# A change to a kernel

A Trainium2 kernel in Tile for eight cores. Each change is traced through the code before it is run; then its result is given, and at the end why.

## The inputs

From the reference program:

~~~python
kernel_name = 'mk_adj_preln_d4_adj_r2_0ffb12'
~~~

The reference program's inputs, by name, type and shape, before any split over the cores:

~~~text
x: bfloat16 [8, 2048, 128]
adj: bfloat16 [2048, 2048]
L0_gnn_W: bfloat16 [128, 128]
L1_gnn_W: bfloat16 [128, 128]
L1_gnn_a: bfloat16 [256, 1]
L2_gnn_Wg0: bfloat16 [128, 128]
L2_gnn_bg0: bfloat16 [128]
L2_gnn_Wg1: bfloat16 [128, 128]
L2_gnn_bg1: bfloat16 [128]
L2_gnn_Wih: bfloat16 [4, 512, 128]
L2_gnn_Whh: bfloat16 [4, 512, 128]
L2_gnn_bih: bfloat16 [4, 512]
L2_gnn_bhh: bfloat16 [4, 512]
L3_gnn_W1: bfloat16 [256, 128]
L3_gnn_b1: bfloat16 [256]
L3_gnn_g1: bfloat16 [256]
L3_gnn_be1: bfloat16 [256]
L3_gnn_W2: bfloat16 [128, 256]
L3_gnn_b2: bfloat16 [128]
L3_gnn_g2: bfloat16 [128]
L3_gnn_be2: bfloat16 [128]
~~~

## The kernel

This version passes the check below.

~~~python
import concourse.bass as bass
from concourse import masks, mybir
from concourse.libnrt import PhysicalAddress, get_dma_mask_from_physical, logical_to_physical_core_id
BF = mybir.dt.bfloat16
F32 = mybir.dt.float32
ALU = mybir.AluOpType
ACT = mybir.ActivationFunctionType
AX = mybir.AxisListType.X
GRP = [list(range(8))]
EPS = 1e-5
def input_shard_spec():
    return {"x": (("core_a", "core_b", "hbm"), None, None)}
def kernel(tc, ins, outs):
    nc = tc.nc
    V, S_, G_, PE, SY = nc.vector, nc.scalar, nc.gpsimd, nc.tensor, nc.sync
    out = outs[0]
    adj = ins["adj"]
    pid = nc.sync.partition_id()
    with (
        tc.sbuf_pool(name="const", bufs=1) as C,
        tc.sbuf_pool(name="work", bufs=1) as W,
        tc.psum_pool(name="ps", bufs=1) as PS,
    ):
        E1 = tc.sbuf_pool(name="early", bufs=1)
        X = E1.__enter__()
        class Ring:
            def __init__(self, banks):
                self.b, self.i = banks, 0
            def __call__(self, shape, dt, name="rb"):
                k = self.b[self.i % len(self.b)]
                self.i += 1
                return PS.tile(shape, dt, name=name, tag=f"b{k}")
        def bank(i, shape=(128, 512), dt=F32, name="bk"):
            return PS.tile(list(shape), dt, name=name, tag=f"b{i}")
        idn = C.tile([128, 128], BF, name="idn")
        masks.make_identity(nc, idn[:])
        ones = C.tile([128, 128], BF, name="ones")
        V.memset(ones[:], 1.0)
        zeros = C.tile([128, 512], BF, name="zeros")
        V.memset(zeros[:], 0.0)
        mhalf = C.tile([128, 16], F32, name="mhalf")
        V.memset(mhalf[:], -0.5)
        def zstart(ps_ap):
            PE.matmul(ps_ap, lhsT=zeros[:, 0:128], rhs=zeros[:, 0:ps_ap.shape[-1]], start=True, stop=False, skip_group_check=True)
        def after(a, b):
            tc.add_manual_dep(a.ins, b.ins.name, mybir.DependencyInfo(mybir.DependencyClass.NoSync, mybir.DependencyReason.DATA), reason="issue order")
        def throttle(a, b):
            tc.add_manual_dep(a.ins, b.ins.name, mybir.DependencyInfo(mybir.DependencyClass.Sync, mybir.DependencyReason.DATA), reason="few loads in flight")
        SM = X.tile([128, 16, 2048], BF, name="SM")
        AT = C.tile([128, 16, 2048], BF, name="AT")
        xin = X.tile([128, 16, 129], BF, name="xin", tag="xin")
        off = pid * 256
        asl, acol = [], []
        for t in range(2):
            a = X.tile([128, 2048], BF, name=f"asl{t}", tag="pt", bufs=2)
            SY.dma_start(out=a[:], in_=adj[bass.ds(off + t * 128, 128), :])
            asl.append(a)
        for t in range(2):
            a = X.tile([128, 8, 256], BF, name=f"acol{t}", tag="ptp", bufs=2)
            SY.dma_start(out=a[:], in_=adj[t * 1024:(t + 1) * 1024, bass.ds(off, 256)].rearrange("(t p) m -> p t m", p=128))
            acol.append(a)
        w0 = C.tile([128, 128], BF, name="w0")
        w1e = C.tile([128, 130], BF, name="w1e")
        wg0 = C.tile([128, 128], BF, name="wg0")
        wg1 = C.tile([128, 128], BF, name="wg1")
        l3w1 = W.tile([128, 2, 128], BF, name="l3w1")
        l3w2 = W.tile([128, 2, 128], BF, name="l3w2")
        rows = W.tile([64, 128], BF, name="rows")
        V.memset(rows[:], 0.0)
        bgr = C.tile([1, 2, 128], BF, name="bgr")
        bg0b = C.tile([128, 128], BF, name="bg0b")
        dgb = C.tile([128, 16, 1], BF, name="dgb")
        rowlist = [("L1_gnn_a", 2), ("L2_gnn_bg0", 1), ("L2_gnn_bg1", 1), ("L3_gnn_g1", 2), ("L3_gnn_be1", 2),
                   ("L3_gnn_g2", 1), ("L3_gnn_be2", 1), ("L2_gnn_bih", 16), ("L2_gnn_bhh", 16)]
        rpos, r = {}, 0
        small = [(w1e[:, 0:128], ins["L1_gnn_W"][:, :])]
        for nm, n in rowlist:
            src = ins[nm]
            src = src.rearrange("a b -> (a b)") if len(src.shape) == 2 else src[:]
            small.append((rows[r:r + n, :], src.rearrange("(r c) -> r c", c=128)))
            rpos[nm] = r
            r += n
        small += [
            (l3w1[:], ins["L3_gnn_W1"].rearrange("(b q) d -> q b d", q=128)),
            (l3w2[:], ins["L3_gnn_W2"].rearrange("q (b h) -> q b h", b=2)),
            (wg0[:], ins["L2_gnn_Wg0"][:, :]), (wg1[:], ins["L2_gnn_Wg1"][:, :]),
            (bg0b[:], ins["L2_gnn_bg0"][:].unsqueeze(0).to_broadcast([128, 128])),
            (bgr[:, 1, :], ins["L2_gnn_bg1"][:].unsqueeze(0)),
            (dgb[:], bass.AP(adj.tensor if hasattr(adj, "tensor") else adj, 0, [[2049, 128], [2049 * 128, 16], [1, 1]]))]
        S_.dma_start(out=xin[:, :, 0:128], in_=ins["x"][0].rearrange("(t p) f -> p t f", p=128))
        S_.dma_start(out=w0[:], in_=ins["L0_gnn_W"][:, :])
        fly = []
        for k in range(16):
            d = SY.dma_start(out=SM[:, k, :], in_=adj[k * 128:(k + 1) * 128, :])
            if 3 <= k < 9:
                throttle(d, fly[k - 3])
            fly.append(d)
            if k >= 8:
                for d, s in small[(k - 8) * 2:(k - 8) * 2 + 2]:
                    SY.dma_start(out=d, in_=s)
        for d, s in small[16:]:
            SY.dma_start(out=d, in_=s)
        tp = Ring([4, 5, 6, 7])
        dpk = W.tile([128, 2, 4], F32, name="dpk")
        for t in range(2):
            rj = W.tile([128, 2048], BF, name="rj", tag="h")
            S_.activation(rj[:], asl[t][:], ACT.Copy, accum_out=dpk[:, t, 2:3])
        pcs = bank(0, [128, 2], name="pcs")
        for t in range(2):
            for j in range(16):
                PE.matmul(pcs[:, t:t + 1], lhsT=acol[j // 8][:, j % 8, t * 128:(t + 1) * 128], rhs=ones[:, 0:1], start=(j == 0), stop=(j == 15), skip_group_check=True)
        V.tensor_copy(dpk[:, :, 3], pcs[:])
        for t in range(2):
            for hf in range(2):
                p = tp([128, 1024], BF)
                for j in range(8):
                    PE.transpose(p[:, j * 128:(j + 1) * 128], acol[hf][:, j, t * 128:(t + 1) * 128], idn[:])
                ssl = W.tile([128, 1024], BF, name="ssl", tag="zc", bufs=3)
                V.tensor_tensor(ssl[:], p[:], asl[t][:, hf * 1024:(hf + 1) * 1024], ALU.add)
                S_.activation(ssl[:], ssl[:], ACT.Relu, accum_out=dpk[:, t, hf:hf + 1])
        ds = W.tile([128, 2], F32, name="ds")
        e0 = W.tile([128, 2], F32, name="e0")
        pk = W.tile([128, 2, 3], F32, name="pk")
        V.tensor_copy(pk[:, :, 1:3], dpk[:, :, 2:4])
        V.tensor_tensor(ds[:], dpk[:, :, 0], dpk[:, :, 1], ALU.add)
        V.tensor_scalar(e0[:], ds[:], 0.0, 2.0, ALU.is_equal, ALU.mult)
        V.scalar_tensor_tensor(ds[:], ds[:], 1.0, e0[:], ALU.mult, ALU.add)
        V.tensor_scalar(ds[:], ds[:], 0.5, None, ALU.mult)
        G_.tensor_tensor(pk[:, :, 0], ds[:], mhalf[:, 0:2], ALU.pow)
        dd = W.tile([128, 16, 3], F32, name="dd")
        with tc.collective(replica_groups=GRP, shared_outs=[dd[:]], sems=1) as cc:
            (recv,) = cc.sems
            n = cc.remote_dma_broadcast_einops(dd[:].rearrange("p (r t) k -> p r (t k)", r=8), pk[:].rearrange("p t k -> p (t k)"), remote_sem=recv, repeat="R p f -> S p R f")
            got_dd = cc.wait_inc(recv, n, acquire=[dd[:]])
        q = C.tile([128, 16], F32, name="q")
        iq = C.tile([128, 16], F32, name="iq")
        nhq = C.tile([128, 16], F32, name="nhq")
        V.tensor_copy(q[:], dd[:, :, 0])
        V.reciprocal(iq[:], q[:])
        V.tensor_scalar(nhq[:], q[:], -0.5, None, ALU.mult)
        xt = C.tile([128, 16, 128], F32, name="xt")
        def ln_stats(src, ts, rs=None):
            nt = len(ts)
            st = W.tile([128, 4, 6], F32, name="st", tag="st", bufs=2)
            mv = W.tile([128, 4, 2], F32, name="mv", tag="mv", bufs=4)
            if rs is None:
                rs = W.tile([128, 4], F32, name="rs", tag="rs", bufs=4)
            for u, t in enumerate(ts):
                V.bn_stats(st[:, u, :], src[:, t, :])
                V.bn_aggr(mv[:, u, :], st[:, u, :])
            V.tensor_scalar(rs[:, 0:nt], mv[:, 0:nt, 1], EPS, None, ALU.add)
            G_.tensor_tensor(rs[:, 0:nt], rs[:, 0:nt], mhalf[:, 0:nt], ALU.pow)
            return mv, rs
        def ln_nb(mv, rs, nt):
            nb = W.tile([128, 4], F32, name="nb", tag="nb", bufs=4)
            V.tensor_scalar(nb[:, 0:nt], mv[:, 0:nt, 0], -1.0, None, ALU.mult)
            G_.tensor_tensor(nb[:, 0:nt], nb[:, 0:nt], rs[:, 0:nt], ALU.mult)
            return nb
        C4 = [list(range(c * 4, c * 4 + 4)) for c in range(4)]
        h = W.tile([128, 16, 128], BF, name="h", tag="h")
        hw = W.tile([128, 16, 129], BF, name="hw", tag="hb")
        rs0 = W.tile([128, 16], F32, name="rs0")
        xb = Ring([1, 2, 3])
        for c in range(4):
            mv, rs = ln_stats(xin[:, :, 0:128], C4[c], rs0[:, c * 4:c * 4 + 4])
            p = xb([128, 512], BF)
            for u, t in enumerate(C4[c]):
                V.tensor_scalar(h[:, t, :], xin[:, t, 0:128], mv[:, u, 0:1], 0.0, ALU.subtract, ALU.max)
                PE.transpose(p[:, u * 128:(u + 1) * 128], h[:, t, :], idn[:])
            hT = W.tile([128, 512], BF, name="hT", tag="zc", bufs=3)
            V.tensor_copy(hT[:], p[:])
            p = xb([128, 4, 128], F32)
            for u, t in enumerate(C4[c]):
                PE.matmul(p[:, u, :], lhsT=hT[:, u * 128:(u + 1) * 128], rhs=w0[:], start=True, stop=True)
            S_.activation(hw[:, c * 4:c * 4 + 4, 0:128], p[:], ACT.Copy)
        hq = W.tile([128, 16, 128], BF, name="hq", tag="h")
        hd = X.tile([128, 16, 128], BF, name="hd", tag="Gr")
        V.tensor_tensor(nhq[:], nhq[:], rs0[:], ALU.mult)
        V.tensor_tensor(iq[:], iq[:], rs0[:], ALU.mult)
        for t in range(16):
            V.tensor_scalar(hq[:, t, :], hw[:, t, 0:128], nhq[:, t:t + 1], None, ALU.mult)
        acc = [bank(i, name="acc") for i in range(4)]
        for c in range(4):
            zstart(acc[c][:])
        def r3(ap):
            return ap.rearrange("p (j c) -> p j c", c=128)
        def mask_step(k):
            kc = slice(k * 128, (k + 1) * 128)
            V.tensor_scalar(SM[:, 0:k + 1, kc], AT[:, 0:k + 1, kc], 0.0, None, ALU.not_equal)
            if k:
                V.tensor_scalar(SM[:, k, 0:k * 128], AT[:, k, 0:k * 128], 0.0, None, ALU.not_equal)
        cols = C.tile([128, 64], F32, name="cols")
        colsb = C.tile([128, 2], BF, name="colsb")
        w1T = C.tile([128, 256], BF, name="w1T")
        w2T = C.tile([128, 2, 128], BF, name="w2T")
        wT = W.tile([128, 128], BF, name="wT")
        lb = C.tile([128, 16], F32, name="lb")
        wa1 = W.tile([128, 1], F32, name="wa1")
        wa1b = C.tile([128, 128], BF, name="wa1b")
        def weight_prep():
            p = tp([128, 1024], BF)
            for j in range(2):
                PE.transpose(p[:, j * 128:(j + 1) * 128], l3w1[:, j, :], idn[:])
                PE.transpose(p[:, 256 + j * 128:256 + (j + 1) * 128], l3w2[:, j, :], idn[:])
            PE.transpose(p[:, 512:640], w1e[:, 0:128], idn[:])
            PE.transpose(p[:, 640:704], rows[:], idn[0:64, 0:64])
            V.tensor_copy(wT[:], p[:, 512:640])
            V.tensor_copy(cols[:], p[:, 640:704])
            V.tensor_copy(colsb[:], p[:, 640:642])
            V.tensor_copy(w1T[:], p[:, 0:256])
            V.tensor_copy(w2T[:], p[:, 256:512].rearrange("p (b c) -> p b c", b=2))
            a0, a1 = rpos["L2_gnn_bih"], rpos["L2_gnn_bhh"]
            V.tensor_tensor(lb[:], cols[:, a0:a0 + 16], cols[:, a1:a1 + 16], ALU.add)
            p = tp([128, 2], F32)
            PE.matmul(p[:], lhsT=wT[:], rhs=colsb[:], start=True, stop=True)
            V.tensor_copy(w1e[:, 128:129], p[:, 1:2])
            V.tensor_copy(w1e[:, 129:130], p[:, 0:1])
            V.tensor_copy(wa1[:], p[:, 0:1])
            V.tensor_scalar(wa1b[:], ones[:], wa1[:, 0:1], None, ALU.mult)
        POOLK = (2, 3, 4, 5, 6, 7, 8, 9, 10, 11, 12, 13)
        def row_part(k):
            sv = SM[:, k, 0:k * 128]
            V.tensor_scalar(sv, sv, 0.0, None, ALU.max)
            for j in range(k):
                PE.matmul(acc[j // 4][:, (j % 4) * 128:(j % 4) * 128 + 128], lhsT=SM[:, k, j * 128:(j + 1) * 128], rhs=hq[:, k, :], start=False, stop=False, skip_group_check=True)
        for k in range(16):
            kc = slice(k * 128, (k + 1) * 128)
            for hf in range(2):
                p = tp([128, 1024], BF)
                for j in range(8):
                    jj = hf * 8 + j
                    PE.transpose(p[:, j * 128:(j + 1) * 128], SM[:, k, jj * 128:(jj + 1) * 128], idn[:])
                S_.activation(AT[:, hf * 8:hf * 8 + 8, kc], r3(p[:]), ACT.Copy)
                n = min(8, k + 1 - hf * 8)
                if n > 0:
                    sv = SM[:, hf * 8:hf * 8 + n, kc]
                    V.tensor_tensor(sv, r3(p[:, 0:n * 128]), sv, ALU.add)
                    V.tensor_scalar(sv, sv, 0.0, None, ALU.max)
            ak = acc[k // 4][:, (k % 4) * 128:(k % 4) * 128 + 128]
            if k:
                sv = SM[:, k, 0:k * 128]
                ti = (G_ if k in POOLK else V).tensor_tensor(sv, sv, AT[:, k, 0:k * 128], ALU.add)
                if k == POOLK[0]:
                    after(ti, got_dd)
            if k > 1:
                row_part(k - 1)
            for j in range(k + 1):
                PE.matmul(ak, lhsT=SM[:, j, kc], rhs=hq[:, j, :], start=False, stop=False, skip_group_check=True)
            if k == 15:
                row_part(15)
            if k >= 5:
                mask_step(k - 5)
            if 6 <= k < 10:
                c = k - 6
                for t in C4[c]:
                    S_.activation(hd[:, t, :], hw[:, t, 0:128], ACT.Copy, scale=iq[:, t:t + 1])
                PE.matmul(acc[c][:], lhsT=idn[:], rhs=hd[:, c * 4:c * 4 + 4, :], start=False, stop=False, skip_group_check=True)
            if k == 11:
                weight_prep()
        x2 = C.tile([128, 16, 128], F32, name="x2")
        h = W.tile([128, 16, 128], BF, name="h", tag="h")
        Gr = X.tile([128, 2048], BF, name="Gr", tag="Gr")
        JORD = [0, 1, 2, 3, 4, 5, 6, 7, 8, 9, 10, 11, 12, 13, 14, 15]
        ATILES = (1, 5, 9)
        PTILES = (2, 6, 10, 14)
        whf = X.tile([128, len(ATILES), 129], BF, name="whf")
        s12 = W.tile([128, 16, 2], F32, name="s12")
        E2 = W.tile([128, 16], F32, name="E2")
        T2 = W.tile([128, 16], F32, name="T2")
        NT2 = W.tile([128, 16], F32, name="NT2")
        F2 = W.tile([128, 16], F32, name="F2")
        tpb = Ring([4, 5, 6, 7])
        lnv = {}
        def stage_a(c):
            r0 = W.tile([128, 4, 128], BF, name="r0", tag="r0", bufs=2)
            for u in range(4):
                t = c * 4 + u
                S_.activation(r0[:, u, :], acc[c][:, u * 128:(u + 1) * 128], ACT.Relu, scale=q[:, t:t + 1])
            (V if c == 0 else G_).tensor_tensor(xt[:, c * 4:c * 4 + 4, :], xin[:, c * 4:c * 4 + 4, 0:128], r0[:], ALU.add)
            mv, rs = ln_stats(xt, C4[c])
            lnv[c] = (mv, rs, ln_nb(mv, rs, 4))
        def stage_b(c):
            mv, rs, nb = lnv[c]
            p = tpb([128, 512], BF)
            for u, t in enumerate(C4[c]):
                if u % 2:
                    V.tensor_scalar(h[:, t, :], xt[:, t, :], mv[:, u, 0:1], rs[:, u:u + 1], ALU.subtract, ALU.mult)
                else:
                    S_.activation(h[:, t, :], xt[:, t, :], ACT.Relu, scale=rs[:, u:u + 1], bias=nb[:, u:u + 1])
                PE.transpose(p[:, u * 128:(u + 1) * 128], h[:, t, :], idn[:])
            hT = W.tile([128, 512], BF, name="hT", tag="zc", bufs=3)
            V.tensor_scalar(hT[:], p[:], 0.0, None, ALU.max)
            p = tpb([128, 512], F32)
            PE.matmul(p[:], lhsT=wa1b[:], rhs=hT[:], start=True, stop=True)
            S_.activation(Gr[:, c * 512:(c + 1) * 512], p[:], ACT.Exp, scale=0.8)
            pw = []
            for v in range(2):
                p = tpb([128, 2, 256], F32)
                pw.append(p)
                cv = slice(c * 4 + v * 2, c * 4 + v * 2 + 2)
                for u in range(2):
                    w = v * 2 + u
                    PE.matmul(p[:, u, 0:130], lhsT=hT[:, w * 128:(w + 1) * 128], rhs=w1e[:], start=True, stop=True)
                S_.activation(E2[:, cv], p[:, :, 128], ACT.Exp)
                S_.activation(T2[:, cv], p[:, :, 128], ACT.Exp, scale=-0.8)
                S_.activation(F2[:, cv], p[:, :, 128], ACT.Exp, scale=0.2)
            c4 = slice(c * 4, c * 4 + 4)
            V.tensor_copy(whx[:, c4, 128], E2[:, c4])
            for v in range(2):
                t0 = c * 4 + v * 2
                V.tensor_tensor(whx[:, t0:t0 + 2, 0:128], pw[v][:, :, 0:128], E2[:, t0:t0 + 2].unsqueeze(2).to_broadcast([128, 2, 128]), ALU.mult)
                for u in range(2):
                    t = t0 + u
                    if t in ATILES:
                        i = ATILES.index(t)
                        S_.activation(whf[:, i, 0:128], pw[v][:, u, 0:128], ACT.Copy, scale=F2[:, t:t + 1])
                        V.tensor_copy(whf[:, i, 128:129], F2[:, t:t + 1])
                V.tensor_copy(s12[:, t0:t0 + 2, :], pw[v][:, :, 128:130])
            V.tensor_scalar(NT2[:, c4], T2[:, c4], -1.0, None, ALU.mult)
        stage_a(0)
        mask_step(11)
        stage_a(1)
        whx = W.tile([128, 16, 129], BF, name="whx", tag="hb")
        stage_b(0)
        stage_a(2)
        mask_step(12)
        stage_b(1)
        stage_a(3)
        mask_step(13)
        stage_b(2)
        mask_step(14)
        stage_b(3)
        mask_step(15)
        att = [bank(i, [128, 387], name="att") for i in range(6)]
        aview = [att[t // 3][:, (t % 3) * 129:(t % 3) * 129 + 129] for t in range(16)]
        for b in range(6):
            zstart(att[b][:])
        pts = {}
        def prep(j):
            kind = "a" if j in ATILES else "p" if j in PTILES else "d"
            pt = X.tile([128, 2048], BF, name="pt" + kind, tag={"a": "pta", "p": "ptp", "d": "pt"}[kind], bufs=2)
            if kind == "a":
                S_.activation(pt[:], Gr[:], ACT.Relu, bias=NT2[:, j:j + 1])
            else:
                V.tensor_scalar(pt[:], Gr[:], T2[:, j:j + 1], None, ALU.max)
            if kind == "p":
                G_.tensor_tensor(pt[:], pt[:], SM[:, j, :], ALU.mult)
            pts[j] = pt
        def finish_(j):
            pt = pts.pop(j)
            if j in ATILES:
                for t in range(16):
                    PE.matmul(aview[t], lhsT=SM[:, j, t * 128:(t + 1) * 128], rhs=whf[:, ATILES.index(j), :], start=False, stop=False, skip_group_check=True)
            if j not in PTILES:
                V.tensor_tensor(pt[:], pt[:], SM[:, j, :], ALU.mult)
            for t in range(16):
                PE.matmul(aview[t], lhsT=pt[:, t * 128:(t + 1) * 128], rhs=whx[:, j, :], start=False, stop=False, skip_group_check=True)
        order = [j for j in range(16)]
        early = [j for j in order if j in PTILES or j in ATILES]
        dts = [j for j in order if j not in early]
        prep(PTILES[0])
        prep(ATILES[0])
        done_p = done_a = 1
        for j in order:
            if j in dts:
                prep(j)
            if j in ATILES and done_a < len(ATILES):
                prep(ATILES[done_a])
                done_a += 1
            if j == PTILES[done_p - 1] - 1 and done_p < len(PTILES):
                prep(PTILES[done_p])
                done_p += 1
            finish_(j)
        dinv = C.tile([128, 16], F32, name="dinv")
        V.tensor_tensor(dinv[:], dd[:, :, 1], dd[:, :, 2], ALU.add)
        V.scalar_tensor_tensor(dinv[:], dinv[:], 1.0, dgb[:, :, 0], ALU.add, ALU.subtract)
        G_.tensor_tensor(dinv[:], dinv[:], mhalf[:], ALU.pow)
        rd = W.tile([128, 16], F32, name="rd")
        for b in range(6):
            n = min(3, 16 - b * 3)
            V.reciprocal(rd[:, b * 3:b * 3 + n], att[b][:].rearrange("p (t k) -> p t k", k=129)[:, 0:n, 128])
            for u in range(n):
                t = b * 3 + u
                if u == 2:
                    S_.activation(x2[:, t, :], aview[t][:, 0:128], ACT.Copy, scale=rd[:, t:t + 1])
                    G_.tensor_tensor(x2[:, t, :], x2[:, t, :], xt[:, t, :], ALU.add)
                else:
                    V.scalar_tensor_tensor(x2[:, t, :], aview[t][:, 0:128], rd[:, t:t + 1], xt[:, t, :], ALU.mult, ALU.add)
        E1.__exit__(None, None, None)
        E2_ = tc.sbuf_pool(name="late", bufs=1, reuse_waits="tile")
        L = E2_.__enter__()
        AB = [6, 7, 0, 1]
        rg = Ring([2, 3, 4, 5])
        rsb = W.tile([128, 16], BF, name="rsb")
        dinvb = W.tile([128, 16], BF, name="dinvb")
        rsB = L.tile([128, 2048], BF, name="rsB")
        dinvB = L.tile([128, 2048], BF, name="dinvB")
        V.tensor_copy(rsb[:], dd[:, :, 1])
        V.tensor_copy(dinvb[:], dinv[:])
        h = W.tile([128, 16, 128], BF, name="h", tag="h")
        for c in range(4):
            mv, rs = ln_stats(x2, C4[c])
            nb = ln_nb(mv, rs, 4)
            for u, t in enumerate(C4[c]):
                if u % 2:
                    V.tensor_scalar(h[:, t, :], x2[:, t, :], mv[:, u, 0:1], rs[:, u:u + 1], ALU.subtract, ALU.mult)
                    V.tensor_scalar(h[:, t, :], h[:, t, :], 0.0, None, ALU.max)
                else:
                    S_.activation(h[:, t, :], x2[:, t, :], ACT.Relu, scale=rs[:, u:u + 1], bias=nb[:, u:u + 1])
        wihT = L.tile([128, 2048], BF, name="wihT")
        whhT = L.tile([128, 2048], BF, name="whhT")
        wraw = []
        for nm in ("L2_gnn_Wih", "L2_gnn_Whh"):
            src = L.tile([128, 16, 128], BF, name="wraw", tag="wraw", bufs=2)
            SY.dma_start(out=src[:], in_=ins[nm].rearrange("p (g q) h -> q (p g) h", q=128))
            wraw.append(src)
        def lstm_w(i, hf):
            p = rg([128, 1024], BF)
            for j in range(8):
                PE.transpose(p[:, j * 128:(j + 1) * 128], wraw[i][:, hf * 8 + j, :], idn[:])
            S_.activation((wihT, whhT)[i][:, hf * 1024:(hf + 1) * 1024], p[:], ACT.Copy)
        def row_bc(dst, src, c, ring=rg):
            p = ring([128, 512], F32)
            for u in range(4):
                t = c * 4 + u
                PE.matmul(p[:, u * 128:(u + 1) * 128], lhsT=src[:, t:t + 1].to_broadcast([128, 128]), rhs=idn[:], start=True, stop=True)
            S_.activation(dst[:, c * 512:(c + 1) * 512], p[:], ACT.Copy)
        acc = [bank(i, name="acc") for i in AB]
        for m in range(16):
            for c in range(4):
                PE.matmul(acc[c][:], lhsT=h[:, m, :], rhs=AT[:, m, c * 512:(c + 1) * 512], start=(m == 0), stop=(m == 15))
            if 4 <= m < 8:
                row_bc(rsB, rsb, m - 4)
            if 8 <= m < 12:
                lstm_w((m - 8) // 2, m % 2)
            if m >= 12:
                row_bc(dinvB, dinvb, m - 12)
        h1 = W.tile([128, 16, 128], BF, name="h1", tag="hb")
        for c in range(4):
            ag = W.tile([128, 512], BF, name="ag", tag="zc" if c % 2 else "r0", bufs=2 + c % 2)
            (S_.activation(ag[:], acc[c][:], ACT.Copy) if c % 2 == 0 else V.tensor_copy(ag[:], acc[c][:]))
            p = rg([128, 4, 128], F32)
            c4 = slice(c * 4, c * 4 + 4)
            for u in range(4):
                t = c * 4 + u
                PE.matmul(p[:, u, :], lhsT=ag[:, u * 128:(u + 1) * 128], rhs=wg0[:], start=True, stop=(c % 2 == 0))
                if c % 2:
                    PE.matmul(p[:, u, :], lhsT=rsB[0:1, t * 128:(t + 1) * 128], rhs=bg0b[0:1, :], start=False, stop=True)
                else:
                    V.scalar_tensor_tensor(h1[:, t, :], bg0b[:], dd[:, t, 1:2], p[:, u, :], ALU.mult, ALU.add)
            if c % 2:
                S_.activation(h1[:, c4, :], p[:], ACT.Relu)
            else:
                V.tensor_scalar(h1[:, c4, :], h1[:, c4, :], 0.0, None, ALU.max)
        hl = L.tile([128, 2048], BF, name="hl")
        LB = [2, 4, 5, 4]
        lacc, lag = {}, {}
        def l2b_mm(c, m0, m1):
            if m0 == 0:
                lacc[c] = bank(LB[c], name="acc")
            for m in range(m0, m1):
                PE.matmul(lacc[c][:], lhsT=h1[:, m, :], rhs=AT[:, m, c * 512:(c + 1) * 512], start=(m == 0), stop=(m == 15))
            if m1 == 16:
                lag[c] = W.tile([128, 512], BF, name="ag", tag="zc", bufs=3)
                V.tensor_copy(lag[c][:], lacc[c][:])
        def l2b_fin(c):
            cs = slice(c * 512, (c + 1) * 512)
            p = bank(LB[c], name="pm")
            PE.matmul(p[:], lhsT=wg1[:], rhs=lag[c][:], start=True, stop=False)
            PE.matmul(p[:], lhsT=bgr[:, 1, :], rhs=rsB[0:1, cs], start=False, stop=True)
            V.tensor_scalar(hl[:, cs], p[:], 0.0, None, ALU.max)
        rings = [Ring([6, 7, 0]), Ring([1, 2, 3]), Ring([4, 5])]
        def chain(parts, ci):
            for pp, lo, hi in parts:
                nw = (hi - lo) // pp
                hv = hl[:, lo:lo + nw * pp].rearrange("p (w s) -> p w s", s=pp)
                cst = hprev = None
                pre = {}
                def xmm(gi, s):
                    p = rings[ci]([128, 512], F32, name="lp")
                    wsl = slice((pp - 1) * 512 + gi * 128, (pp - 1) * 512 + gi * 128 + 128)
                    PE.matmul(p[:, 0:nw], lhsT=wihT[:, wsl], rhs=hv[:, :, s], start=True, stop=(s == 0))
                    pre[gi] = (p, wsl)
                for s in range(pp):
                    g = {}
                    for gi in ((0, 2, 3) if s == 0 else (0, 2, 1, 3)):
                        if gi not in pre:
                            xmm(gi, s)
                        p, wsl = pre.pop(gi)
                        if s:
                            PE.matmul(p[:, 0:nw], lhsT=whhT[:, wsl], rhs=hprev[:, 0:nw], start=False, stop=True)
                        gt = L.tile([128, 512], BF, name=f"g{gi}", tag=f"g{gi}{ci}", bufs=2)
                        S_.activation(gt[:, 0:nw], p[:, 0:nw], ACT.Tanh if gi == 2 else ACT.Sigmoid,
                                      bias=lb[:, (pp - 1) * 4 + gi:(pp - 1) * 4 + gi + 1])
                        g[gi] = gt
                    cn = L.tile([128, 512], BF, name="cn", tag=f"cn{ci}", bufs=3)
                    V.tensor_tensor(cn[:, 0:nw], g[0][:, 0:nw], g[2][:, 0:nw], ALU.mult)
                    if s:
                        V.tensor_tensor(cst[:, 0:nw], cst[:, 0:nw], g[1][:, 0:nw], ALU.mult)
                        V.tensor_tensor(cn[:, 0:nw], cn[:, 0:nw], cst[:, 0:nw], ALU.add)
                    cst = cn
                    yield
                    th = L.tile([128, 512], BF, name="th", tag=f"th{ci}", bufs=2)
                    S_.activation(th[:, 0:nw], cn[:, 0:nw], ACT.Tanh)
                    if s == pp - 1:
                        V.tensor_tensor(hv[:, :, s], th[:, 0:nw], g[3][:, 0:nw], ALU.mult)
                    else:
                        hprev = L.tile([128, 512], BF, name="hp", tag=f"hp{ci}", bufs=2)
                        V.tensor_tensor(hprev[:, 0:nw], th[:, 0:nw], g[3][:, 0:nw], ALU.mult)
                        for gi in (0, 2, 1, 3)[:len(rings[ci].b)]:
                            xmm(gi, s + 1)
                    yield
        chains = [
            chain([(1, 0, 512), (1, 512, 768), (2, 0, 768), (3, 0, 768), (4, 0, 768)], 0),
            chain([(1, 768, 1024), (1, 1024, 1536), (2, 768, 1536), (3, 768, 1536), (4, 768, 1536)], 1),
            chain([(1, 1536, 2048), (2, 1536, 2048), (3, 1536, 2046), (4, 1536, 2048)], 2),
        ]
        phases = [22, 22, 20]
        def go(*cs):
            for c in cs:
                if phases[c]:
                    phases[c] -= 1
                    next(chains[c])
        h3 = W.tile([128, 16, 128], BF, name="h", tag="h")
        a3, lnx = {}, {}
        groups = [[0, 1, 2], [3, 4, 5], [6, 7, 8], [9, 10, 11], [12, 13], [14, 15]]
        xr = Ring([1])
        xe = Ring([1, 3])
        def x3a(gi):
            ts = groups[gi]
            nt = len(ts)
            p = (xr if gi < 4 else xe)([128, 512], BF)
            for u, t in enumerate(ts):
                PE.transpose(p[:, u * 128:(u + 1) * 128], hl[:, t * 128:(t + 1) * 128], idn[:])
            tsl = slice(ts[0], ts[-1] + 1)
            V.tensor_tensor(x2[:, tsl, :], x2[:, tsl, :], p[:, 0:nt * 128].rearrange("p (u f) -> p u f", f=128), ALU.add)
            mv, rs = ln_stats(x2, ts)
            G_.tensor_tensor(rs[:, 0:nt], rs[:, 0:nt], dinv[:, tsl], ALU.mult)
            lnx[gi] = (mv, rs, ln_nb(mv, rs, nt) if gi >= 4 else None)
        def x3h(gi):
            mv, rs, nb = lnx[gi]
            for u, t in enumerate(groups[gi]):
                if gi < 4 or u == 1:
                    V.tensor_scalar(h3[:, t, :], x2[:, t, :], mv[:, u, 0:1], rs[:, u:u + 1], ALU.subtract, ALU.mult)
                else:
                    S_.activation(h3[:, t, :], x2[:, t, :], ACT.Relu, scale=rs[:, u:u + 1], bias=nb[:, u:u + 1])
            for u, t in enumerate(groups[gi]):
                if gi < 4 or u == 1:
                    V.tensor_scalar(h3[:, t, :], h3[:, t, :], 0.0, None, ALU.max)
        def x3mm(ms, cl):
            for c in cl:
                if c not in a3:
                    a3[c] = bank((6, 7, 0, 2)[c], name="acc")
            for m in ms:
                for c in cl:
                    PE.matmul(a3[c][:], lhsT=h3[:, m, :], rhs=AT[:, m, c * 512:(c + 1) * 512], start=(m == 0), stop=False, skip_group_check=True)
        ET = mybir.EngineType
        with tc.manual_schedule(engines={ET.PE, ET.Activation, ET.DVE}):
            l2b_mm(0, 0, 16)
            l2b_mm(1, 0, 4)
            l2b_fin(0)
            l2b_mm(1, 4, 12)
            go(0)
            l2b_mm(1, 12, 16)
            l2b_mm(2, 0, 4)
            go(0)
            l2b_fin(1)
            l2b_mm(2, 4, 12)
            go(0, 1)
            l2b_mm(2, 12, 16)
            l2b_mm(3, 0, 4)
            go(0, 0, 1)
            l2b_fin(2)
            l2b_mm(3, 4, 10)
            go(1, 0)
            l2b_mm(3, 10, 16)
            go(0, 1, 1)
            go(0)
            l2b_fin(3)
            go(1, 0, 2)
            while phases[0]:
                go(1, 2, 0)
            rings[1] = Ring([2, 3])
            go(1)
            x3a(0)
            go(2)
            x3a(1)
            go(1, 2)
            x3h(0)
            go(1, 2)
            x3h(1)
            go(1)
            x3mm(groups[0], range(3))
            go(2, 1)
            x3mm(groups[1], range(3))
            while phases[1]:
                go(2, 1)
            go(2)
            x3a(2)
            go(2)
            x3a(3)
            go(2)
            x3h(2)
            go(2)
            x3h(3)
            go(2)
            x3mm(groups[2], range(3))
            go(2)
            x3mm(groups[3], range(3))
            while phases[2]:
                go(2)
            x3a(4)
            x3a(5)
            x3mm(range(12), [3])
            x3h(4)
            x3h(5)
        acc, h = a3, h3
        z = L.tile([128, 2, 2048], BF, name="z")
        st1 = W.tile([128, 2, 4, 6], F32, name="st1")
        for c in range(4):
            cs = slice(c * 512, (c + 1) * 512)
            for m in range(12, 16):
                PE.matmul(acc[c][:], lhsT=h[:, m, :], rhs=AT[:, m, cs], start=False, stop=False, skip_group_check=True)
            for u in range(4):
                PE.matmul(acc[c][:, u * 128:(u + 1) * 128], lhsT=h[:, c * 4 + u, :], rhs=idn[:], start=False, stop=True, skip_group_check=True)
            ag = W.tile([128, 512], BF, name="ag", tag="zc", bufs=3)
            V.tensor_tensor(ag[:], acc[c][:], dinvB[:, cs], ALU.mult)
            for b in range(2):
                p = rg([128, 512], F32)
                PE.matmul(p[:], lhsT=w1T[:, b * 128:(b + 1) * 128], rhs=ag[:], start=True, stop=True)
                V.bn_stats(st1[:, b, c, :], p[:])
                S_.activation(z[:, b, cs], p[:], ACT.Copy)
        x3b = W.tile([128, 16, 128], BF, name="x3b", tag="hb")
        x3T = L.tile([128, 2048], BF, name="x3T")
        for c in range(4):
            G_.tensor_copy(x3b[:, c * 4:c * 4 + 4, :], x2[:, c * 4:c * 4 + 4, :])
            p = rg([128, 512], BF)
            for u in range(4):
                PE.transpose(p[:, u * 128:(u + 1) * 128], x3b[:, c * 4 + u, :], idn[:])
            S_.activation(x3T[:, c * 512:(c + 1) * 512], p[:], ACT.Copy)
        def bn_scale(st, nb_, gname, bname, uid):
            ev = W.tile([128, 8, nb_ * 24], F32, name=f"ev{uid}")
            with tc.collective(replica_groups=GRP, shared_outs=[ev[:]], sems=1) as cc:
                (recv,) = cc.sems
                n = cc.remote_dma_broadcast_einops(ev[:], st[:].rearrange("p b c k -> p (b c k)"), remote_sem=recv, repeat="R p f -> S p R f")
                cc.wait_inc(recv, n, acquire=[ev[:]])
            m2 = W.tile([128, nb_, 2], F32, name=f"m2{uid}")
            e2 = W.tile([128, nb_, 192], F32, name=f"e2{uid}")
            sc = W.tile([128, nb_], F32, name=f"sc{uid}")
            bi = W.tile([128, nb_], F32, name=f"bi{uid}")
            for b in range(nb_):
                V.tensor_copy(e2[:, b, :].rearrange("p (r k) -> p r k", r=8), ev[:, :, b * 24:(b + 1) * 24])
                V.bn_aggr(m2[:, b, :], e2[:, b, :])
            V.tensor_scalar(sc[:], m2[:, :, 1], EPS, None, ALU.add)
            G_.tensor_tensor(sc[:], sc[:], mhalf[:, 0:nb_], ALU.pow)
            g0, b0 = rpos[gname], rpos[bname]
            V.tensor_tensor(sc[:], sc[:], cols[:, g0:g0 + nb_], ALU.mult)
            V.tensor_tensor(bi[:], m2[:, :, 0], sc[:], ALU.mult)
            V.tensor_tensor(bi[:], cols[:, b0:b0 + nb_], bi[:], ALU.subtract)
            return sc, bi
        sc1, bi1 = bn_scale(st1, 2, "L3_gnn_g1", "L3_gnn_be1", "a")
        hz = L.tile([128, 2, 2048], BF, name="hz")
        st2 = W.tile([128, 1, 4, 6], F32, name="st2")
        for c in range(4):
            cs = slice(c * 512, (c + 1) * 512)
            o2 = bank((6, 7, 0, 1)[c], name="o2")
            for b in range(2):
                if b == 0:
                    S_.activation(hz[:, b, cs], z[:, b, cs], ACT.Relu, scale=sc1[:, b:b + 1], bias=bi1[:, b:b + 1])
                else:
                    V.tensor_scalar(hz[:, b, cs], z[:, b, cs], sc1[:, b:b + 1], bi1[:, b:b + 1], ALU.mult, ALU.add)
                    V.tensor_scalar(hz[:, b, cs], hz[:, b, cs], 0.0, None, ALU.max)
                PE.matmul(o2[:], lhsT=w2T[:, b, :], rhs=hz[:, b, cs], start=(b == 0), stop=(b == 1))
            V.bn_stats(st2[:, 0, c, :], o2[:])
        ob = L.tile([128, 16, 128], BF, name="ob")
        x3v = x3T[:].rearrange("f (p t) -> f t p", t=16)
        hzv = hz[:].rearrange("f b (p t) -> f b t p", t=16)
        fin = [rg([128, 4, 128], F32, name="fin") for c in range(4)]
        for c in range(4):
            zstart(fin[c][:].rearrange("p u f -> p (u f)"))
            for u in range(4):
                PE.matmul(fin[c][:, u, :], lhsT=x3v[:, c * 4 + u, :], rhs=idn[:], start=False, stop=False, skip_group_check=True)
        sc2, bi2 = bn_scale(st2, 1, "L3_gnn_g2", "L3_gnn_be2", "b")
        dsc = W.tile([128, 128], BF, name="dsc")
        dbi = W.tile([128, 128], BF, name="dbi")
        w2s = W.tile([128, 2, 128], BF, name="w2s")
        V.tensor_scalar(dsc[:], idn[:], sc2[:, 0:1], None, ALU.mult)
        p = bank(6, [128, 128], name="scb")
        PE.matmul(p[:], lhsT=ones[:], rhs=dsc[:], start=True, stop=True)
        V.tensor_scalar(dbi[:], idn[:], bi2[:, 0:1], None, ALU.mult)
        for b in range(2):
            V.tensor_tensor(w2s[:, b, :], w2T[:, b, :], p[:], ALU.mult)
        for c in range(4):
            for u in range(4):
                PE.matmul(fin[c][:, u, :], lhsT=ones[:], rhs=dbi[:], start=False, stop=False, skip_group_check=True)
        for c in range(4):
            for u in range(4):
                for b in range(2):
                    PE.matmul(fin[c][:, u, :], lhsT=hzv[:, b, c * 4 + u, :], rhs=w2s[:, b, :], start=False, stop=True, skip_group_check=True)
            if c % 2:
                S_.activation(ob[:, c * 4:c * 4 + 4, :], fin[c][:], ACT.Copy)
            else:
                V.tensor_copy(ob[:, c * 4:c * 4 + 4, :], fin[c][:])
        obf = ob[:].rearrange("p t f -> p (t f)")
        halves = [AT[:, 0:4, :].rearrange("p a (b c) -> p (a b) c", c=1024), AT[:, 4:8, :].rearrange("p a (b c) -> p (a b) c", c=1024)]
        def route(src, node, rank):
            home = src - src % 8
            a = logical_to_physical_core_id(home + rank, node, trn_type="TRN2")
            b = logical_to_physical_core_id(home, node, trn_type="TRN2")
            return PhysicalAddress.from_phys(b), get_dma_mask_from_physical(a, b)
        with tc.collective(replica_groups=GRP, shared_outs=[halves[0], halves[1]], sems=2) as cc:
            for arm in tc.SwitchCoreId([mybir.EngineType.Pool]):
                rank = arm.logical % 8
                if rank:
                    to, mask = route(arm.logical, arm.node_id_4, rank)
                    for hf in range(2):
                        cc.remote_dma(halves[hf][:, rank, :], obf[:, hf * 1024:(hf + 1) * 1024], remote_sem=cc.sems[hf],
                                      pid=to.pnc, routing_id=to.rid, dma_engine_mask=mask)
                else:
                    cc.wait_entry_barrier(synchronizes=[halves[0], halves[1]])
                    n = sum(bin(route(arm.logical, arm.node_id_4, r)[1]).count("1") for r in range(1, 8))
                    for hf in range(2):
                        cc.wait_inc(cc.sems[hf], n, acquire=[halves[hf]])
        for hf in range(2):
            for b in range(8):
                src = halves[hf][:, b, :] if b else obf[:, hf * 1024:(hf + 1) * 1024]
                (SY if b % 2 else S_).dma_start(out=out[b].rearrange("(p t) f -> p (t f)", p=128)[:, hf * 1024:(hf + 1) * 1024], in_=src)
        E2_.__exit__(None, None, None)
~~~

## The check

Each version is built for the chip and then run in the instruction-level simulator with its race detector on. The run must end, and the outputs must be finite and agree with the reference within bounds. A version can fail by a data race, a semaphore race, a deadlock, NaN or inf, wrong values, a read of memory that it has not written, or a refusal by the build. The simulator fills memory that was never written with NaN and refuses most reads of bytes that still belong to an earlier tile. Tile gives a tile its slot at its first write; tiles of one tag take their slots in the order in which the code first writes them, while other ready work may be reordered; a deadlock over slots is found when the kernel is built.

## Change 1, to the kernel above

~~~diff
--- before.py
+++ after.py
@@ -147,6 +147,7 @@
                 rs = W.tile([128, 4], F32, name="rs", tag="rs", bufs=4)
             for u, t in enumerate(ts):
                 V.bn_stats(st[:, u, :], src[:, t, :])
+            for u in range(nt):
                 V.bn_aggr(mv[:, u, :], st[:, u, :])
             V.tensor_scalar(rs[:, 0:nt], mv[:, 0:nt, 1], EPS, None, ALU.add)
             G_.tensor_tensor(rs[:, 0:nt], rs[:, 0:nt], mhalf[:, 0:nt], ALU.pow)
@@ -547,13 +548,12 @@
             for u, t in enumerate(groups[gi]):
                 if gi < 4 or u == 1:
                     V.tensor_scalar(h3[:, t, :], h3[:, t, :], 0.0, None, ALU.max)
-        def x3mm(ms, cl):
-            for c in cl:
+        def x3mm_some(todo, n):
+            for _ in range(min(n, len(todo))):
+                m, c = todo.pop(0)
                 if c not in a3:
                     a3[c] = bank((6, 7, 0, 2)[c], name="acc")
-            for m in ms:
-                for c in cl:
-                    PE.matmul(a3[c][:], lhsT=h3[:, m, :], rhs=AT[:, m, c * 512:(c + 1) * 512], start=(m == 0), stop=False, skip_group_check=True)
+                PE.matmul(a3[c][:], lhsT=h3[:, m, :], rhs=AT[:, m, c * 512:(c + 1) * 512], start=(m == 0), stop=False, skip_group_check=True)
         ET = mybir.EngineType
         with tc.manual_schedule(engines={ET.PE, ET.Activation, ET.DVE}):
             l2b_mm(0, 0, 16)
@@ -578,40 +578,44 @@
             go(0)
             l2b_fin(3)
             go(1, 0, 2)
-            while phases[0]:
-                go(1, 2, 0)
+            while phases[0] > 2:
+                go(1, 0, 1, 0, 2)
+            go(1, 0, 1, 0)
             rings[1] = Ring([2, 3])
-            go(1)
+            mm = []
+            if phases[1] % 2 == 0:
+                go(1)
             x3a(0)
-            go(2)
+            go(1, 2)
             x3a(1)
             go(1, 2)
             x3h(0)
+            mm += [(m, c) for m in groups[0] for c in range(3)]
             go(1, 2)
             x3h(1)
-            go(1)
-            x3mm(groups[0], range(3))
-            go(2, 1)
-            x3mm(groups[1], range(3))
+            mm += [(m, c) for m in groups[1] for c in range(3)]
             while phases[1]:
-                go(2, 1)
-            go(2)
+                x3mm_some(mm, 2)
+                go(1, 2)
             x3a(2)
+            x3mm_some(mm, 3)
             go(2)
             x3a(3)
+            x3mm_some(mm, 3)
             go(2)
             x3h(2)
+            mm += [(m, 3) for m in range(6)]
+            x3mm_some(mm, 3)
             go(2)
             x3h(3)
-            go(2)
-            x3mm(groups[2], range(3))
-            go(2)
-            x3mm(groups[3], range(3))
+            mm += [(m, c) for m in range(6, 12) for c in range(4)]
             while phases[2]:
+                x3mm_some(mm, 4)
                 go(2)
             x3a(4)
+            x3mm_some(mm, 4)
             x3a(5)
-            x3mm(range(12), [3])
+            x3mm_some(mm, 99)
             x3h(4)
             x3h(5)
         acc, h = a3, h3
@@ -633,7 +637,7 @@
         x3b = W.tile([128, 16, 128], BF, name="x3b", tag="hb")
         x3T = L.tile([128, 2048], BF, name="x3T")
         for c in range(4):
-            G_.tensor_copy(x3b[:, c * 4:c * 4 + 4, :], x2[:, c * 4:c * 4 + 4, :])
+            S_.activation(x3b[:, c * 4:c * 4 + 4, :], x2[:, c * 4:c * 4 + 4, :], ACT.Copy)
             p = rg([128, 512], BF)
             for u in range(4):
                 PE.transpose(p[:, u * 128:(u + 1) * 128], x3b[:, c * 4 + u, :], idn[:])
~~~

### Trace

1. Hunks in order.
 - `ln_stats`: the per-tile pair `bn_stats`/`bn_aggr` becomes two loops. Touches `st` (bufs 2) and `mv` (bufs 4).
 - `x3mm` becomes `x3mm_some(todo, n)`, which pops `(m, c)` pairs. Touches `a3` in banks 6, 7, 0, 2, plus `h3` and `AT`.
 - The schedule inside `tc.manual_schedule`: the order of `go`, `x3a`, `x3h` and the matmul pieces. Touches rings 0 (6, 7, 0), 1 (1, 2, 3 then 2, 3) and 2 (4, 5), `xr` (1), `xe` (1, 3), and `phases`.
 - `x3b` is copied by `S_.activation` instead of `G_.tensor_copy`. Touches tag `hb`.

2. `ln_stats`. `V.bn_stats(st[:, u, :], src[:, t, :])` writes slices u = 0..nt-1 of a [128, 4, 6] tile, and then `for u in range(nt): V.bn_aggr(mv[:, u, :], st[:, u, :])` reads exactly those. For a group of two tiles, u = 0, 1 are written and 0, 1 read. Does same-engine order leave the read unguarded? The Trainium skill's Vector page warns that a read after write on one engine is not made safe by the DRAIN. Here both instructions use a pool tile, so the dependency is tracked and a wait generated. The neighbour on DVE is `V.tensor_scalar(rs[:, 0:nt], mv[:, 0:nt, 1], ...)`, still after every `bn_aggr`. No unwritten slice is read.

3. Phase counts. One LSTM step yields twice: phase A (gates, `cn`) and phase B (`th`, `hprev`, early `xmm`). An even remainder means A is next. Starting from 22, 22, 20:
 - `go(0)`, `go(0)`: 20, 22, 20.
 - `go(0, 1)`: 19, 21. `go(0, 0, 1)`: 17, 20. `go(1, 0)`: 16, 19.
 - `go(0, 1, 1)`: 15, 17. `go(0)`: 14. `go(1, 0, 2)`: 13, 16, 19.
 - `while phases[0] > 2: go(1, 0, 1, 0, 2)`: first trip 11, 14, 18; third trip 7, 10, 16; the sixth and last leaves 1, 4, 13.
 - `go(1, 0, 1, 0)`: chain 1 to 3, chain 0 to 0, chain 1 to 2, and the last `go` on 0 does nothing because of `if phases[c]`.
 Result: 0, 2, 13. No generator is advanced past its end.

4. Question: does the ring swap strand a tile in bank 1? At `rings[1] = Ring([2, 3])` chain 1 has 2 phases left, so phase A of s = 3 in part pp = 4 is next. The phase B just run placed three tiles through `(0, 2, 1, 3)[:len(rings[ci].b)]`, one in each of banks 1, 2 and 3. Were `x3a(0)` issued now, its transposes into bank 1 would wait on an activation queued after them on in-order engines. But `if phases[1] % 2 == 0: go(1)` fires (2 is even). That phase A pops gates 0, 2, 1 with their activations, then calls `xmm(3)`, which takes bank 2 from the new ring. Bank 2's occupant was one of those three and its activation is already earlier in the order; gate 3's own activation follows. Only afterwards does `x3a(0)` take bank 1, whose last reader is earlier on ACT. The parity test closes it.

5. The rest of chain 1. `go(1, 2)` takes it to 0 with phase B of s = pp-1, which makes no early `xmm`; chain 2 is at 12. `x3a(1)` reuses bank 1 after the `V.tensor_tensor(x2...)` of `x3a(0)`. The next two `go(1, 2)` advance only chain 2, to 11 and 10. `while phases[1]:` runs zero trips, so its `x3mm_some(mm, 2)` never executes.

6. Does any `x3a` read `hl` before its chain ends? Tiles 0–5 (columns 0–767) are chain 0's, which is at 0 before `x3a(0)`. Tiles 6–11 (768–1535) are chain 1's, at 0 before `x3a(2)`. Tiles 12–15 are chain 2's, and `x3a(4)` follows `while phases[2]`. Every reader comes after the final `hv[:, :, s]` write in its columns.

7. Interleaving within the six trips. Do two chains share a slot? Tags `g{gi}{ci}`, `cn{ci}`, `th{ci}` and `hp{ci}` carry the chain number, and banks {6, 7, 0}, {1, 2, 3}, {4, 5} are disjoint. Within one chain, `hprev` of step s is read by the `whhT` matmuls of s+1, and its slot is reused by step s+2; each release precedes the reuse in written order. A double advance of one chain lengthens stalls but creates no backward wait.

8. Accounting for `mm`. After `x3h(1)` the list holds 9 + 9 = 18 pairs with c = 0..2.
 - After `x3a(2)`: pops (0,0), (0,1), (0,2), all with `start=(m == 0)`. Three more follow after `x3a(3)`: m = 1.
 - After `x3h(2)`, `(m, 3)` for m 0..5 is appended; three pops: m = 2. Nine of the 18 remain.
 - After `x3h(3)`, 24 pairs for m 6..11, c 0..3; chain 2 is at 7.
 - `while phases[2]`: 7 trips of 4 = 28 pops. The third trip pops (5,2) and then (0,3), (1,3), (2,3), so bank 2's accumulation also begins at m = 0.
 - 4 after `x3a(4)`; then `x3mm_some(mm, 99)` takes min(99, 7) = 7.
 Total 9 + 28 + 4 + 7 = 48 = 12 × 4. Every pair is issued once, and the final loop adds m 12..15.

9. Is `h3[:, m, :]` written before each matmul? m 0–5 come from `x3h(0)` and `x3h(1)`, before the first pop. m 6–8 come from `x3h(2)` and 9–11 from `x3h(3)`, and these pairs are only appended after it. Nothing reads early.

10. Bank 2 for `a3[3]`. It is now claimed during chain 2. Chain 1, which owned banks 2 and 3, is at 0, and its last gate tiles were read by ACT earlier. `xe` uses banks 1 and 3 only. Each accumulator sits alone in its bank, so no `start` clears another group's bits; the Trainium skill's PSUM page gives the zero region as the whole bank.

 After the block, `rg` has been called 16 times, so its next tile also wants bank 2, while `a3[3]` lives until the c = 3 `ag`. Does that close a cycle? This loop is outside `manual_schedule`. `ag0` waits with its slot; `ag1` uses banks 4 and 5 and frees its `zc` slot; `ag2` takes the third slot and `ag3` the freed one; `ag3` reads `a3[3]` and frees bank 2. Three `zc` buffers suffice.

11. Temporaries across x3a/x3h. `mv` and `rs` are live for at most two groups at once (0,1; 2,3; 4,5) against bufs 4. `nb` exists for groups 4 and 5 only. Closed by counting.

12. `S_.activation(x3b[...], x2[...], ACT.Copy)`: fp32 SBUF to bf16 SBUF, both [128, 4, 128], legal for ScalarE. All of `x2` is written by `x3a(0)`..`x3a(5)`. The `hb` slot's earlier tile is `h1`, last read by `l2b_mm(3, 10, 16)`. The ACT neighbours ahead of the loop are the `z` copies, outside the manual region, so neither must precede the other. The transposes that read `x3b` follow by tracked dependency.

13. Names: no call to `x3mm` remains; `mm` is set before its first `+=`; `groups` and `a3` exist already.

14. Weighing. No fault was found. The riskiest access is the transpose of `x3a(0)` into bank 1 straight after the ring swap; it is closed by `if phases[1] % 2 == 0:` with the computed value 2. Next comes the early claim of bank 2, closed by c = 3 being appended only after `while phases[1]`. The forecast is that this version should pass.

Verdict before the run: it passes the check (chance of passing: 90 in 100).

### Result

The version passed the check.

## Why change 1 passed

A near version deadlocked:

~~~text
concourse.bass_interp.DeadlockException: Deadlock detected!
Tile rb_2759 (needed by I-2760, InstMatmult from kernel.py::535) is waiting for a slot of tag 'b1' of pool 'ps' (bufs=1); all of that tag's slots are held by lp_2755.
If the tiles on a line above must be live at the same time, raise bufs= for their tag or give some of them another tag.
Core 0, ins I-2761, InstMatmult from kernel.py::535 deadlocked waiting for instruction I-2760, InstMatmult from kernel.py::535 to start in instruction I-2761
Core 0, ins I-2762, InstMatmult from kernel.py::535 deadlocked waiting for instruction I-2761, InstMatmult from kernel.py::535 to start in instruction I-2762
[cut]
~~~

From that version to this one:

~~~diff
--- before.py
+++ after.py
@@ -584,4 +584,6 @@
             rings[1] = Ring([2, 3])
             mm = []
+            if phases[1] % 2 == 0:
+                go(1)
             x3a(0)
             go(1, 2)
~~~

The easiest place to break is the hand-over of bank 1 from chain 1's ring to `xr = Ring([1])`. Inside `tc.manual_schedule`, PE, Activation and DVE keep the written order.

After `go(1, 0, 1, 0)` chain 1 has 2 phases left. The phase it ran last called `xmm` for gates 0, 2 and 1, one tile in each of banks 1, 2 and 3. Each is freed only when its gate's activation reads it, after a `whhT` matmul on PE in the next phase.

In this version `if phases[1] % 2 == 0:` is true, so `go(1)` puts those matmuls and activations ahead of `x3a(0)`. Gate 3 takes bank 2 from `Ring([2, 3])`, whose earlier tile is read by then. The transposes of `x3a(0)` find bank 1 released.

The near version lacks those two lines. Its message says `rb_2759` waits for tag `b1`, held by `lp_2755`: the tile of `x3a(0)`, whose transpose is line 535 by the diff's line numbers and whose ring names its tiles `rb`, against an early gate tile of chain 1, which `xmm` names `lp`. I-2761 then waits for I-2760 to start, and PE cannot reach the `whhT` matmul queued behind. The slot limit is stated by the message (`bufs=1`); the kept order comes from the code.

The 48 popped pairs each run once, after their `h3` rows are written. The run shows no chip result.

The trace in hindsight. The trace holds; Step 4 decided it: it computed 2 phases left, found the early tiles in banks 1, 2 and 3, and foresaw the stall that the near version's message shows. The recounts agree: phases 0, 2, 13 after the drain; six trips; 9 + 28 + 4 + 7 = 48 pops; 16 earlier calls of `rg`. Its stall names the activation queued after the transposes; the link through PE is the `whhT` matmul which that activation needs. The pass settles, for the build and simulator, the doubts about the early claim of bank 2, the slot order of `zc`, and the ScalarE copy into `x3b`. No step rested on left-out lines.

To carry over. When a hand-ordered schedule gives a single-slot PSUM bank to a new user, count the generator's phases at that point and check that every tile it placed ahead in that bank has its reader, and the matmul that reader needs, written earlier.
